# Sync-engine hand-over from the left sweep of adjacency tiles to the right-hand reloads, and the time of the second load of x

A Trainium2 kernel in raw Bass, reviewed for correctness before it was run.

## The reference

~~~python
import numpy as np
import jax
import jax.numpy as jnp
def _softmax(x, axis=-1):
    return jax.nn.softmax(x, axis=axis)
def _gelu(x):
    return jax.nn.gelu(x, approximate=True)
def _silu(x):
    return jax.nn.silu(x)
def _sigmoid(x):
    return jax.nn.sigmoid(x)
def _layernorm(x, axis=-1, eps=1e-05):
    m = jnp.mean(x, axis=axis, keepdims=True)
    v = jnp.var(x, axis=axis, keepdims=True)
    return (x - m) / jnp.sqrt(v + eps)
def _scatter_add(tgt, idx, src, axis=0):
    return tgt.at[idx].add(src)
def _segment_sum(src, seg, n):
    return jax.ops.segment_sum(src, seg, n)
kernel_name = 'mk_adj_preln_d1_adj_r2_1dba7e'
def setup_inputs(seed: int=0):
    np.random.seed(seed)
    _w = jnp.asarray
    def _rec_inputs():
        import jax
        import jax.numpy as jnp
        _gk = jax.random.key(seed)
        x = -0.0002928 + 1 * jax.random.normal(jax.random.fold_in(_gk, 1), (4096, 256), jnp.float32)
        _a = jax.random.bernoulli(jax.random.fold_in(_gk, 2), 0.000488281, (4096, 4096))
        _a = jnp.logical_or(_a, jnp.swapaxes(_a, -1, -2))
        _a = jnp.logical_or(_a, jnp.eye(4096, dtype=bool))
        _af = _a.astype(jnp.float32)
        _af = _af * jax.random.uniform(jax.random.fold_in(_gk, 3), (4096, 4096), jnp.float32, 0.05, 1)
        adj = _af
        return (x, adj)
    x, adj = _rec_inputs()
    def _L0_gnn_setup():
        import jax, jax.numpy as jnp
        import numpy as np
        N = 4096
        DIN = 256
        DOUT = 256
        key = jax.random.key(seed)
        k1, k2, k3 = jax.random.split(key, 3)
        x = jax.random.normal(k1, (N, DIN), dtype=jnp.float32)
        adj = jax.random.uniform(k2, (N, N), dtype=jnp.float32)
        W = jax.random.normal(k3, (DIN, DOUT), dtype=jnp.float32) * (1.0 / np.sqrt(DIN))
        b = jnp.zeros((DOUT,), dtype=jnp.float32)
        return {'x': x, 'adj': adj, 'W': W, 'b': b}
    _L0_gnn_all = _L0_gnn_setup()
    _L0_gnn_in = {k: v for k, v in _L0_gnn_all.items() if k in ('W', 'b')}
    del _L0_gnn_all
    return {'x': x, 'adj': adj, 'L0_gnn_W': _L0_gnn_in['W'], 'L0_gnn_b': _L0_gnn_in['b']}
def reference(x, adj, L0_gnn_W, L0_gnn_b):
    import jax
    import jax.numpy as jnp
    def _L0_gnn_ref(x, adj, W, b):
        import jax, jax.numpy as jnp
        import numpy as np
        N = 4096
        DIN = 256
        DOUT = 256
        rowsum = adj.sum(axis=1)
        d_inv_sqrt = jnp.where(rowsum > 0, rowsum ** (-0.5), 0.0)
        normalized_adj = d_inv_sqrt[:, None] * adj * d_inv_sqrt[None, :]
        support = normalized_adj @ x
        out = support @ W + b
        return jax.nn.relu(out)
    h = jnp.maximum(_layernorm(x, axis=-1), 0.0)
    x = x + _L0_gnn_ref(h, adj, L0_gnn_W, L0_gnn_b)
    return x
_drawn_inputs = setup_inputs
def setup_inputs(seed=0):
    import zlib
    import numpy as np
    out = dict(_drawn_inputs(seed))
    spreads = {'L0_gnn_b': (0.0, 0.1)}
    factors = {}
    for name, (base, spread) in spreads.items():
        noise = np.random.default_rng([zlib.crc32(name.encode()), seed]).standard_normal(out[name].shape)
        drawn = base * np.exp(spread * noise) if base else spread * noise
        out[name] = jnp.asarray(drawn.astype(out[name].dtype))
    for name, factor in factors.items():
        out[name] = (out[name] * factor).astype(out[name].dtype)
    return out
~~~

## The kernel before

This version passed the check below.

~~~python
from contextlib import ExitStack
import numpy as np
import concourse.bass as bass
from concourse import mybir
ALU = mybir.AluOpType
ACT = mybir.ActivationFunctionType
AX = mybir.AxisListType
F32 = mybir.dt.float32
BF16 = mybir.dt.bfloat16
F32R = mybir.dt.float32r
P = 128
QN = 4
R = 32
BANK = 512
DMA = 16
EPS = 1e-5
TINY = float(np.finfo(np.float32).tiny)
def at_least(eng, sem, value):
    if not isinstance(value, int) or value > 0:
        eng.wait_ge(sem, value)
def build(nc, x, adj, w, b, out):
    N, D = x.shape
    SPAN = N // QN
    NT = SPAN // R
    TG = 4
    NS = NT // TG
    GW = TG * R
    KD = D // P
    XP = 4
    XT = NT // XP
    AR = 4
    RING = 4
    SUMMED = 5
    FIRST_TAKES = 12
    QA = QN - 1
    SPLIT = 1
    BUSY = 4
    LAG = 2
    adj_rows = adj.rearrange("(q t r) c -> t r q c", q=QN, r=R)
    x_rows = x.rearrange("(q t r) f -> q r t f", q=QN, r=R)
    out_rows = out.rearrange("(q t r) f -> t q r f", q=QN, r=R)
    def left_groups(T):
        return TG * (T * (T - 1) // 2 + T)
    def left_end(n):
        T, s = divmod(n, TG)
        return left_groups(T) + (s + 1) * T
    def right_groups(T):
        return left_groups(NS) + TG * sum(NS - 1 - u for u in range(T + 1, NS - 1))
    def place(k):
        return (NS - 1 - k // TG) * TG + k % TG
    def group_end(k):
        W, s = divmod(k, TG)
        return left_groups(NS) - TG + s + 1 if W == 0 else right_groups(NS - 1 - W) + (s + 1) * W
    def finished(groups):
        return sum(group_end(k) + LAG <= groups for k in range(NT)) if groups > left_groups(NS) else 0
    loads = []
    for T in reversed(range(NS - 1)):
        rows = 4 if NS - 1 - T <= 2 else 2 if NS - 1 - T <= 4 else 1
        loads += [(T, s, rows) for s in range(0, TG, rows)]
    def load_end(u):
        T, s, rows = loads[u]
        return right_groups(T) + (s + rows) * (NS - 1 - T)
    with ExitStack() as ctx:
        def sb(name, shape, dt=F32):
            return ctx.enter_context(nc.sbuf_tensor(name, shape, dt))
        def ps(name, shape):
            return ctx.enter_context(nc.psum_tensor(name, shape, F32))
        def sem(name):
            return ctx.enter_context(nc.semaphore(name))
        w_sb = sb("w_sb", [P, KD, D])
        b_sb = sb("b_sb", [P, D])
        ident = sb("ident", [P, P])
        same_r = sb("same_r", [P, P])
        own_q = sb("own_q", [P, QN])
        minus_half = sb("minus_half", [P, XT])
        stats = sb("stats", [P, NT, 6])
        mean2 = sb("mean2", [P, XT])
        mean_dif = sb("mean_dif", [P, XT])
        mean_dif2 = sb("mean_dif2", [P, XT])
        m2 = sb("m2", [P, XT])
        m2_eps = sb("m2_eps", [P, XT])
        mean = sb("mean", [P, NT])
        var = sb("var", [P, NT])
        rstd = sb("rstd", [P, NT])
        natural = [sb(f"natural{s}", [P, QN, SPAN]) for s in range(TG)]
        diag = [sb(f"diag{s}", [P, QN, GW]) for s in range(TG)]
        at = [sb(f"at{k}", [P, TG, P]) for k in range(RING)]
        hi = [sb(f"hi{k}", [P, TG, P], F32R) for k in range(RING)]
        lo = [sb(f"lo{k}", [P, TG, P], F32R) for k in range(RING)]
        part_sum = sb("part_sum", [P, NT, QN])
        own_part = sb("own_part", [P, QN])
        row_sum = sb("row_sum", [P, 1])
        row_safe = [sb(f"row_safe{e}", [P, 1]) for e in range(2)]
        row_pos = [sb(f"row_pos{e}", [P, 1]) for e in range(2)]
        row_pow = sb("row_pow", [P, 1])
        d = sb("d", [P, NT])
        G = sb("G", [P, NT, 2, D], F32R)
        acc = sb("acc", [P, NT, D])
        x_again = sb("x_again", [P, TG, D])
        result = [sb(f"result{s}", [P, D]) for s in range(TG)]
        def half(k, i):
            return at[k][:, 2 * i:2 * i + 2, :].rearrange("p t r -> p (t r)")
        centred = [half(j // 2, j % 2) for j in range(AR)]
        hT = [half(2 + j // 2, j % 2) for j in range(AR)]
        hi_total, total = w_sb[:, 0, :], w_sb[:, 1, :]
        junk = [x_again[:, 2 * i:2 * i + 2, :].rearrange("p s f -> p (s f)").bitcast(BF16) for i in range(2)]
        bank = ps("bank", [P, TG, BANK])
        ps_hT = [ps(f"ps_hT{j}", [P, BANK]) for j in range(AR)]
        ps_sum = ps_hT[0:2]
        x_landed = [sem(f"x_landed{c}") for c in range(XP)]
        x_again_landed = [sem(f"x_again_landed{s}") for s in range(TG)]
        w_landed = sem("w_landed")
        b_landed = sem("b_landed")
        consts_made = sem("consts_made")
        stats_step = sem("stats_step")
        mean_ready = sem("mean_ready")
        var_ready = sem("var_ready")
        rstd_ready = sem("rstd_ready")
        centred_ready = sem("centred_ready")
        hT_made = sem("hT_made")
        hT_ready = sem("hT_ready")
        hw_made = sem("hw_made")
        hw_ready = sem("hw_ready")
        natural_landed = [sem(f"natural_landed{s}") for s in range(TG)]
        quarter_summed = sem("quarter_summed")
        last_summed = sem("last_summed")
        diag_copied = sem("diag_copied")
        sum_made = sem("sum_made")
        own_summed = sem("own_summed")
        sum_ready = sem("sum_ready")
        pow_done = sem("pow_done")
        d_ready = sem("d_ready")
        G_ready = sem("G_ready")
        at_ready = sem("at_ready")
        hi_ready = sem("hi_ready")
        lo_ready = sem("lo_ready")
        lo_ready2 = sem("lo_ready2")
        group_used = sem("group_used")
        G_hi_made = sem("G_hi_made")
        acc_saved = sem("acc_saved")
        hi_totalled = sem("hi_totalled")
        bank_taken = sem("bank_taken")
        biased_ready = sem("biased_ready")
        result_ready = sem("result_ready")
        stored = [sem(f"stored{s}") for s in range(TG)]
        pool_step = sem("pool_step")
        block = ctx.enter_context(nc.Block())
        def rows_of(eng, groups):
            if groups and 2 * groups % RING == 0:
                with eng.Fori(0, 2) as h:
                    for e in range(2):
                        yield 2 * h + e, e * groups
            else:
                for s in range(TG):
                    yield s, s * groups
        def right_part(slot, i, T):
            width = (NS - 1 - T) * GW
            flat = natural[slot][:, :, :].rearrange("p q c -> p (q c)")
            return flat[:, i * QN * width:(i + 1) * QN * width].rearrange("p (q c) -> p q c", q=QN)
        @block.sync
        def _(sp):
            for c in range(XP):
                for q in range(QN):
                    sp.dma_start(acc[q * R:(q + 1) * R, c * XT:(c + 1) * XT, :],
                                 x_rows[q, :, c * XT:(c + 1) * XT, :]).then_inc(x_landed[c], DMA)
                if c == 0:
                    sp.dma_start(w_sb[:, :, :], w.rearrange("(k p) n -> p k n", p=P)).then_inc(w_landed, DMA)
            for n in range(NT):
                s = n % TG
                if n >= TG:
                    sp.wait_ge(quarter_summed, QA * (n - TG + 1))
                    sp.wait_ge(last_summed, QA * (n - TG + 1))
                    sp.wait_ge(diag_copied, n - TG + 1)
                    if n >= 2 * TG:
                        sp.wait_ge(at_ready, left_end(n - TG))
                for q in range(QN):
                    sp.dma_start(natural[s][q * R:(q + 1) * R, :, :],
                                 adj_rows[n, :, :, q * SPAN:(q + 1) * SPAN]).then_inc(natural_landed[s], DMA)
            sp.dma_start(b_sb[:, :], b.partition_broadcast(P)).then_inc(b_landed, DMA)
            def load_right(u):
                T, s, rows = loads[u]
                for i in range(rows):
                    for q in range(QN):
                        sp.dma_start(right_part(u % TG, i, T)[q * R:(q + 1) * R],
                                     adj_rows[TG * T + s + i, :, :, q * SPAN + GW * (T + 1):(q + 1) * SPAN]
                                     ).then_inc(natural_landed[u % TG], DMA)
            def load_x(k):
                for q in range(QN):
                    sp.dma_start(x_again[q * R:(q + 1) * R, k % TG, :], x_rows[q, :, place(k), :]).then_inc(
                        x_again_landed[k % TG], DMA)
            def store(k):
                sp.wait_ge(result_ready, k + 1)
                for q in range(QN):
                    sp.dma_start(out_rows[place(k), q], result[k % TG][q * R:(q + 1) * R, :]).then_inc(
                        stored[k % TG], DMA)
                if k + TG < NT:
                    load_x(k + TG)
            sp.wait_ge(quarter_summed, QA * NT)
            sp.wait_ge(last_summed, QA * NT)
            sp.wait_ge(diag_copied, NT)
            for k in range(TG):
                load_x(k)
            k = 0
            for u in range(len(loads)):
                free = left_end(NT - TG + u) if u < TG else load_end(u - TG)
                for k in range(k, finished(free - 1)):
                    store(k)
                k = finished(free - 1)
                sp.wait_ge(at_ready, free)
                load_right(u)
            for k in range(k, NT):
                store(k)
            for s in range(TG):
                sp.wait_ge(stored[s], QN * DMA * (NT // TG))
        @block.scalar
        def _(act):
            def sum_quarter(n, q):
                if q == 0:
                    act.wait_ge(natural_landed[n % TG], QN * DMA * (n // TG + 1))
                if q == 0:
                    at_least(act, quarter_summed, QA * n)
                elif q == 1:
                    at_least(act, last_summed, QA * min(n, SUMMED))
                else:
                    act.wait_ge(quarter_summed, QA * n + q - 1)
                nc.scalar.activation(junk[q % 2], natural[n % TG][:, q, :], ACT.Copy,
                                     accum_out=part_sum[:, n, q:q + 1]).then_inc(
                                         *((quarter_summed, 1) if q < QA else (last_summed, QA)))
            def take_hw(t):
                if t % XT == 0:
                    act.wait_ge(rstd_ready, t // XT + 1)
                act.wait_ge(hw_made, t + 1)
                nc.scalar.activation(acc[:, t, :], bank[:, t % AR, 0:D], ACT.Copy,
                                     scale=rstd[:, t:t + 1]).then_inc(hw_ready, 1)
            def round_group(k):
                act.wait_ge(at_ready, k + 1)
                at_least(act, group_used, k - RING + 1)
                nc.scalar.copy(hi[k % RING][:, :, :], at[k % RING][:, :, :]).then_inc(hi_ready, 1)
            for t in range(FIRST_TAKES):
                take_hw(t)
            for n in range(SUMMED):
                for q in range(QN):
                    take_hw(FIRST_TAKES + QN * n + q)
                    sum_quarter(n, q)
            k = 0
            for n in range(NT):
                T, s = divmod(n, TG)
                quarters = list(range(QA)) if SUMMED <= n + 1 < NT else []
                for g in range(T):
                    round_group(k)
                    k += 1
                    if T >= BUSY and quarters:
                        sum_quarter(n + 1, quarters.pop(0))
                if s == TG - 1:
                    for j in range(TG):
                        round_group(k)
                        k += 1
                for q in quarters:
                    sum_quarter(n + 1, q)
            for k in range(k, right_groups(-1)):
                round_group(k)
        @block.gpsimd
        def _(pool):
            step = [0]
            def then(ins):
                step[0] += 1
                ins.then_inc(pool_step, 1)
                pool.wait_ge(pool_step, step[0])
            then(nc.gpsimd.memset(minus_half[:, :], -0.5))
            then(nc.gpsimd.memset(ident[:, :], 0.0))
            then(nc.gpsimd.memset(same_r[:, :], 0.0))
            then(nc.gpsimd.memset(own_q[:, :], 0.0))
            then(nc.gpsimd.affine_select(out=ident[:, :], in_=ident[:, :], compare_op=ALU.not_equal, fill=1.0,
                                         base=0, pattern=[[-1, P]], channel_multiplier=1))
            for q in range(QN):
                v = same_r[:, :].rearrange("p (a r) -> p a r", a=QN)
                then(nc.gpsimd.affine_select(out=v, in_=v, compare_op=ALU.not_equal, fill=1.0,
                                             base=-q * R, pattern=[[0, QN], [-1, R]], channel_multiplier=1))
                then(nc.gpsimd.memset(own_q[q * R:(q + 1) * R, q:q + 1], 1.0))
            pool.sem_inc(consts_made, 1)
            for c in range(XP):
                pool.wait_ge(var_ready, c + 1)
                nc.gpsimd.tensor_tensor(out=rstd[:, c * XT:(c + 1) * XT], in0=var[:, c * XT:(c + 1) * XT],
                                        in1=minus_half[:, :], op=ALU.pow).then_inc(rstd_ready, 1)
            def subtract(k, slot):
                pool.wait_ge(hi_ready, k + 1)
                at_least(pool, group_used, k - RING + 1)
                nc.gpsimd.tensor_tensor(out=lo[slot][:, SPLIT:, :], in0=at[slot][:, SPLIT:, :],
                                        in1=hi[slot][:, SPLIT:, :].bitcast(F32),
                                        op=ALU.subtract).then_inc(lo_ready2, 1)
            for s in range(TG):
                pool.wait_ge(natural_landed[s], QN * DMA)
                nc.gpsimd.tensor_copy(diag[s][:, :, :], natural[s][:, :, 0:GW]).then_inc(diag_copied, 1)
            for T in range(NS):
                for i, (s, j0) in enumerate(rows_of(pool, T)):
                    n = TG * T + s
                    for g in range(max(T, 1)):
                        if g < T:
                            subtract(left_groups(T) + s * T + g, (j0 + g) % RING)
                        if g == min(1, max(T - 1, 0)):
                            pool.wait_ge(sum_ready, n + 1)
                            nc.gpsimd.tensor_tensor(out=row_pow[:, :], in0=row_safe[i % 2][:, :],
                                                    in1=minus_half[:, 0:1], op=ALU.pow).then_inc(pow_done, 1)
                            pool.wait_ge(pow_done, n + 1)
                            nc.gpsimd.tensor_tensor(out=d[:, bass.ds(n, 1)], in0=row_pow[:, :],
                                                    in1=row_pos[i % 2][:, :], op=ALU.mult).then_inc(d_ready, 1)
                for j in range(TG):
                    subtract(left_groups(T) + TG * T + j, j)
            for T in reversed(range(NS - 1)):
                W = NS - 1 - T
                for s, j0 in rows_of(pool, W):
                    for g in range(W):
                        subtract(right_groups(T) + s * W + g, (j0 + g) % RING)
        @block.vector
        def _(dve):
            def moments(c):
                tiles = slice(c * XT, (c + 1) * XT)
                before = c * (XT + 2)
                dve.wait_ge(x_landed[c], QN * DMA)
                for t in range(c * XT, (c + 1) * XT):
                    nc.vector.bn_stats(stats[:, t, :], acc[:, t, :]).then_inc(stats_step, 1)
                dve.wait_ge(stats_step, before + XT)
                st = stats[:, tiles, :]
                nc.vector.tensor_tensor(out=mean2[:, :], in0=st[:, :, 1], in1=st[:, :, 4], op=ALU.add)
                nc.vector.tensor_tensor(out=mean_dif[:, :], in0=st[:, :, 1], in1=st[:, :, 4], op=ALU.subtract)
                nc.vector.tensor_tensor(out=m2[:, :], in0=st[:, :, 2], in1=st[:, :, 5],
                                        op=ALU.add).then_inc(stats_step, 1)
                dve.wait_ge(stats_step, before + XT + 1)
                nc.vector.tensor_scalar(mean[:, tiles], mean2[:, :], 0.5, None, ALU.mult).then_inc(mean_ready, 1)
                nc.vector.tensor_tensor(out=mean_dif2[:, :], in0=mean_dif[:, :], in1=mean_dif[:, :], op=ALU.mult)
                nc.vector.tensor_scalar(m2_eps[:, :], m2[:, :], 1.0 / D, EPS, ALU.mult,
                                        ALU.add).then_inc(stats_step, 1)
                dve.wait_ge(stats_step, before + XT + 2)
                nc.vector.scalar_tensor_tensor(out=var[:, tiles], in0=mean_dif2[:, :], scalar=0.25,
                                               in1=m2_eps[:, :], op0=ALU.mult, op1=ALU.add).then_inc(var_ready, 1)
            def centre(i):
                for j in range(AR):
                    t = AR * i + j
                    at_least(dve, hT_made, t - AR + 1)
                    nc.vector.tensor_scalar(centred[j], acc[:, t, :], mean[:, bass.ds(t, 1)],
                                            0.0, ALU.subtract, ALU.max).then_inc(centred_ready, 1)
            def move_hT(i):
                for j in range(AR):
                    t = AR * i + j
                    dve.wait_ge(hT_made, t + 1)
                    at_least(dve, hw_made, t - AR + 1)
                    nc.vector.tensor_copy(hT[j], ps_hT[j][:, 0:D]).then_inc(hT_ready, 1)
            moments(0)
            dve.wait_ge(mean_ready, 1)
            centre(0)
            centre(1)
            move_hT(0)
            for c in range(1, XP):
                moments(c)
                dve.wait_ge(mean_ready, c + 1)
                with dve.Fori(c * XT // AR, (c + 1) * XT // AR) as i:
                    centre(i)
                    move_hT(i - 1)
            move_hT(NT // AR - 1)
            def subtract(k):
                slot = k % RING
                dve.wait_ge(hi_ready, k + 1)
                at_least(dve, group_used, k - RING + 1)
                nc.vector.tensor_tensor(out=lo[slot][:, 0:SPLIT, :], in0=at[slot][:, 0:SPLIT, :],
                                        in1=hi[slot][:, 0:SPLIT, :].bitcast(F32),
                                        op=ALU.subtract).then_inc(lo_ready, 1)
            def move(k, src):
                at_least(dve, lo_ready, k - RING + 1)
                at_least(dve, lo_ready2, k - RING + 1)
                nc.vector.transpose(at[k % RING][:, :, :].rearrange("p t (q r) -> p q t r", q=QN),
                                    src.rearrange("p q (t c) -> p q t c", c=R)).then_inc(at_ready, 1)
            def row_sums(n):
                dve.wait_ge(sum_made, n + 1)
                nc.vector.tensor_tensor_reduce(
                    out=own_part[:, :], in0=ps_sum[n % 2][:, 0:QN], in1=own_q[:, :], scale=1.0,
                    scalar=0.0, op0=ALU.mult, op1=ALU.add,
                    accum_out=row_sum[:, :]).then_inc(own_summed, 1)
                dve.wait_ge(own_summed, n + 1)
                at_least(dve, d_ready, n - 1)
                nc.vector.tensor_scalar(row_safe[n % 2][:, :], row_sum[:, :], TINY, None, ALU.max)
                nc.vector.tensor_scalar(row_pos[n % 2][:, :], row_sum[:, :], 0.0, None,
                                        ALU.is_gt).then_inc(sum_ready, 1)
            dve.wait_ge(consts_made, 1)
            dve.wait_ge(hw_ready, NT)
            dve.wait_ge(diag_copied, TG)
            dve.wait_ge(last_summed, QA * SUMMED)
            k = 0
            for n in range(NT):
                T, s = divmod(n, TG)
                if n >= TG:
                    dve.wait_ge(natural_landed[s], QN * DMA * (T + 1))
                    at_least(dve, at_ready, left_groups(T - 1) + TG * (T - 1) + s + 1)
                    nc.vector.tensor_copy(diag[s][:, :, :],
                                          natural[s][:, :, T * GW:(T + 1) * GW]).then_inc(diag_copied, 1)
                if n >= SUMMED:
                    nc.vector.tensor_reduce(out=part_sum[:, n, QA:QN], in_=natural[s][:, QA, :], op=ALU.add,
                                            axis=AX.X).then_inc(last_summed, QA)
                if T >= 1:
                    dve.wait_ge(group_used, left_groups(T) - TG + s + 1)
                    nc.vector.tensor_copy(hi_total, bank[:, s, 0:D]).then_inc(hi_totalled, 1)
                    dve.wait_ge(hi_totalled, n - TG + 1)
                    nc.vector.tensor_tensor(out=acc[:, n - TG, :], in0=hi_total, in1=bank[:, s, D:2 * D],
                                            op=ALU.add).then_inc(acc_saved, 1)
                if T == 0:
                    row_sums(n)
                for g in range(T):
                    move(k, natural[s][:, :, g * GW:(g + 1) * GW])
                    if g > 0 or s > 0 and T >= BUSY:
                        subtract(k - 1)
                    k += 1
                    if g == min(1, T - 1):
                        row_sums(n)
                if 0 < T < BUSY or T and s == TG - 1:
                    subtract(k - 1)
                dve.wait_ge(d_ready, n + 1)
                nc.vector.tensor_scalar(G[:, n, 0, :], acc[:, n, :], d[:, n:n + 1], None,
                                        ALU.mult).then_inc(G_hi_made, 1)
                dve.wait_ge(G_hi_made, n + 1)
                nc.vector.scalar_tensor_tensor(
                    out=G[:, n, 1, :], in0=acc[:, n, :], scalar=d[:, n:n + 1],
                    in1=G[:, n, 0, :].bitcast(F32), op0=ALU.mult, op1=ALU.subtract).then_inc(G_ready, 1)
                if s == TG - 1:
                    for j in range(TG):
                        move(k, diag[j][:, :, :])
                        if j > 0:
                            subtract(k - 1)
                        k += 1
                    subtract(k - 1)
            def finish(k):
                t, s = place(k), k % TG
                dve.wait_ge(group_used, group_end(k))
                if k < TG:
                    nc.vector.tensor_copy(hi_total, bank[:, s, 0:D]).then_inc(hi_totalled, 1)
                else:
                    nc.vector.tensor_tensor(out=hi_total, in0=bank[:, s, 0:D], in1=acc[:, t, :],
                                            op=ALU.add).then_inc(hi_totalled, 1)
                dve.wait_ge(hi_totalled, NT - TG + k + 1)
                nc.vector.tensor_tensor(out=total, in0=bank[:, s, D:2 * D], in1=hi_total,
                                        op=ALU.add).then_inc(bank_taken, 1)
                dve.wait_ge(bank_taken, k + 1)
                at_least(dve, stored[s], QN * DMA * (k // TG))
                nc.vector.scalar_tensor_tensor(out=result[s][:, :], in0=total, scalar=d[:, t:t + 1],
                                               in1=b_sb[:, :], op0=ALU.mult, op1=ALU.add).then_inc(biased_ready, 1)
                dve.wait_ge(biased_ready, k + 1)
                dve.wait_ge(x_again_landed[s], QN * DMA * (k // TG + 1))
                nc.vector.scalar_tensor_tensor(out=result[s][:, :], in0=result[s][:, :], scalar=0.0,
                                               in1=x_again[:, s, :], op0=ALU.max, op1=ALU.add).then_inc(result_ready, 1)
            dve.wait_ge(acc_saved, NT - TG)
            dve.wait_ge(b_landed, DMA)
            landed = [NT // TG] * TG
            for u, (T, s0, rows) in enumerate(loads):
                slot = u % TG
                landed[slot] += rows
                dve.wait_ge(natural_landed[slot], QN * DMA * landed[slot])
                for i in range(rows):
                    for g in range(NS - 1 - T):
                        move(k, right_part(slot, i, T)[:, :, g * GW:(g + 1) * GW])
                        if k > left_groups(NS):
                            subtract(k - 1)
                        k += 1
                        for f in range(finished(k - 1), finished(k)):
                            finish(f)
            subtract(k - 1)
            for f in range(finished(k), NT):
                finish(f)
        @block.tensor
        def _(pe):
            def transpose_rows(i):
                for j in range(AR):
                    t = AR * i + j
                    pe.wait_ge(centred_ready, t + 1)
                    at_least(pe, hT_ready, t - AR + 1)
                    for f in range(KD):
                        last = nc.tensor.transpose(ps_hT[j][:, f * P:(f + 1) * P], centred[j][:, f * P:(f + 1) * P],
                                                   ident[:, :])
                    last.then_inc(hT_made, 1)
            def project(i):
                for j in range(AR):
                    t = AR * i + j
                    pe.wait_ge(hT_ready, t + 1)
                    at_least(pe, hw_ready, t - AR + 1)
                    for f in range(KD):
                        last = nc.tensor.matmul(bank[:, j, 0:D], hT[j][:, f * P:(f + 1) * P], w_sb[:, f, :],
                                                start=(f == 0), stop=(f == KD - 1))
                    last.then_inc(hw_made, 1)
            pe.wait_ge(consts_made, 1)
            pe.wait_ge(w_landed, DMA)
            transpose_rows(0)
            transpose_rows(1)
            project(0)
            with pe.Fori(1, NT // AR - 1) as i:
                transpose_rows(i + 1)
                project(i)
            project(NT // AR - 1)
            def multiply(k, slot, s, g, first, last):
                pe.wait_ge(hi_ready, k + 1)
                for j in range(TG):
                    nc.tensor.matmul(bank[:, s, :], hi[slot][:, j, :],
                                     G[:, g * TG + j, :, :].rearrange("p a f -> p (a f)"),
                                     start=(first and j == 0), stop=False)
                pe.wait_ge(lo_ready, k + 1)
                for j in range(TG):
                    if j == SPLIT:
                        pe.wait_ge(lo_ready2, k + 1)
                    mm = nc.tensor.matmul(bank[:, s, D:2 * D], lo[slot][:, j, :], G[:, g * TG + j, 0, :],
                                          start=False, stop=(last and j == TG - 1))
                mm.then_inc(group_used, 1)
            pe.wait_ge(hw_ready, NT)
            pe.wait_ge(hT_ready, NT)
            for T in range(NS):
                for i, (s, j0) in enumerate(rows_of(pe, T)):
                    n = TG * T + s
                    pe.wait_ge(quarter_summed, QA * (n + 1))
                    pe.wait_ge(last_summed, QA * (n + 1))
                    at_least(pe, own_summed, n - 1)
                    nc.tensor.matmul(ps_sum[i % 2][:, 0:QN], same_r[:, :], part_sum[:, n, :],
                                     start=True, stop=True).then_inc(sum_made, 1)
                    if T >= 1:
                        pe.wait_ge(acc_saved, n - TG + 1)
                    for g in range(T):
                        multiply(left_groups(T) + s * T + g, (j0 + g) % RING, s, g, g == 0, False)
                pe.wait_ge(G_ready, TG * (T + 1))
                for s in range(TG):
                    multiply(left_groups(T) + TG * T + s, s, s, T, T == 0, True)
            for T in reversed(range(NS - 1)):
                W = NS - 1 - T
                for s, j0 in rows_of(pe, W):
                    pe.wait_ge(bank_taken, TG * (W - 1) + s + 1)
                    for g in range(W):
                        multiply(right_groups(T) + s * W + g, (j0 + g) % RING, s, T + 1 + g, g == 0, g == W - 1)
INPUTS = ["x", "adj", "L0_gnn_W", "L0_gnn_b"]
def kernel(**inputs):
    import concourse.bacc as bacc
    from concourse.bass_utils import run_bass_kernel_spmd
    nc = bacc.Bacc("TRN2", target_bir_lowering=False, num_devices=1)
    arrays, args = {}, []
    for name in INPUTS:
        a = np.ascontiguousarray(inputs[name])
        arrays[f"in_{name}"] = a
        args.append(nc.dram_tensor(f"in_{name}", a.shape, mybir.dt.from_np(a.dtype), kind="ExternalInput").ap())
    out = nc.dram_tensor("out", arrays["in_x"].shape, F32, kind="ExternalOutput").ap()
    build(nc, *args, out)
    r = run_bass_kernel_spmd(nc, [arrays], core_ids=[0])
    return r.results[0]["out"]
~~~

## The change

The sync queue used to wait until every one of the 32 row tiles had been summed and its diagonal block copied before it issued any right-hand reload. Now each of the first four reloads has its own waits for the tile that last occupied its own `natural` slot, so the first reloads start while later tiles are still being worked on. The second fetch of x into `x_again`, which shares memory with the row-sum scratch, moves behind the second reload and waits for the last ScalarE row sum. The aim is to have the right-hand data in SBUF when the right sweep begins.

~~~diff
--- before.py
+++ after.py
@@ -194,21 +194,24 @@
                     sp.dma_start(out_rows[place(k), q], result[k % TG][q * R:(q + 1) * R, :]).then_inc(
                         stored[k % TG], DMA)
                 if k + TG < NT:
                     load_x(k + TG)
-            sp.wait_ge(quarter_summed, QA * NT)
-            sp.wait_ge(last_summed, QA * NT)
-            sp.wait_ge(diag_copied, NT)
-            for k in range(TG):
-                load_x(k)
             k = 0
             for u in range(len(loads)):
                 free = left_end(NT - TG + u) if u < TG else load_end(u - TG)
                 for k in range(k, finished(free - 1)):
                     store(k)
                 k = finished(free - 1)
+                if u < TG:
+                    sp.wait_ge(quarter_summed, QA * (NT - TG + u + 1))
+                    sp.wait_ge(last_summed, QA * (NT - TG + u + 1))
+                    sp.wait_ge(diag_copied, NT - TG + u + 1)
                 sp.wait_ge(at_ready, free)
                 load_right(u)
+                if u == 1:
+                    sp.wait_ge(quarter_summed, QA * NT)
+                    for f in range(TG):
+                        load_x(f)
             for k in range(k, NT):
                 store(k)
             for s in range(TG):
                 sp.wait_ge(stored[s], QN * DMA * (NT // TG))
~~~

## The check

The check is the build for the chip, then a run in the instruction-level simulator with its race detector on. The run must end, and the outputs must be finite and agree with the reference within bounds. The ways it can end:

A. it passes
B. a data race: two accesses to the same memory (SBUF, PSUM or DRAM) that nothing orders, a PSUM bank conflict among them
C. a semaphore race: a wait that different increments can meet, or an increment or clear that is not ordered with a wait and can change what the wait sees
D. deadlock or hang: instructions wait on each other for ever, whether the build finds the cycle, the simulator stops, or the run times out
E. NaN or inf turns up in an output or on the way
F. wrong values: finite, but they differ from the reference by more than the check allows
G. a read of memory that was never written or still holds another tile's data, or an access out of bounds
H. the build refuses the kernel: no space, an operand or instruction that the hardware rules do not allow, or a check of the builder such as low-precision accumulation
I. the chip stops the program with an error

## The review, before the run

Constants: NT=32, TG=4, NS=8, QA=3, `left_groups(7)`=112, `left_groups(8)`=144. Only the sync program changes.

**`natural[u]` overwritten by `load_right(u)`, u=0..3.** The slot last held tile 28+u, which has four kinds of reader.
- ScalarE sums quarters 0..2. After tile 28+u, `quarter_summed` is 3·(29+u) = 87, 90, 93, 96. The new wait `QA * (NT - TG + u + 1)` gives the same numbers.
- VectorE reduces quarter 3 and adds QA to `last_summed`. The waits are again 87 to 96.
- VectorE copies the diagonal block. `diag_copied` reaches 29+u, and the wait is `NT - TG + u + 1`, the same.
- VectorE transposes seven groups. `left_end(28+u)` is 119, 126, 133, 140, and `sp.wait_ge(at_ready, free)` still stands before the load.

Pool touches `natural` only for tiles 0..3. No reader is left uncovered. The old DMA writes are also ordered, because ScalarE and VectorE waited for the full landed count before they signalled.

**`natural_landed[u]`.** The new increments go past 512, the count for eight tiles. Every wait for 512 on that slot comes before the `quarter_summed` and `diag_copied` values that sync waits for, so no reload can satisfy an older wait. VectorE's right-sweep waits start from `landed = [NT // TG] * TG` and add `rows`; for u=0 that is 64·12 = 768. The Trainium skill's page "DMA: Bandwidth & Descriptors" says that only the full count shows the data has landed, and each wait here takes the full count.

**`x_again` against `junk`.** This place deserves the least trust. `junk[0]` lies over slots 0 and 1, `junk[1]` over slots 2 and 3, and ScalarE writes both until tile 31. A per-tile wait would race: after `load_right(1)` only 90 is guaranteed by an explicit wait. The code adds `sp.wait_ge(quarter_summed, QA * NT)`, which is 96 and covers every write for q<3. ScalarE writes `junk` for q=3 only when n<SUMMED. Those writes end at `last_summed`=15, and sync has already waited for 90. `last_summed` is therefore not needed again here. The first four `load_x` calls are ordered.

**Progress.** After u=1 sync blocks until `quarter_summed` is 96. ScalarE issues tile 31's quarters inside its n=30 trip, between rounded groups. They need tile 31's natural load, which was issued in the first loop, and ordinary ring progress. VectorE can reach group 144 with no further sync work. Its first `finish` comes at 145 groups and waits on `x_again_landed`, by which time sync is free to issue. The 96 wait at u=1 makes the later 93 and 96 waits immediate, which does no harm. The old program needed 96 before u=0, so the new waits are weaker throughout.

**Ordering formerly inherited through the barrier.** VectorE used to learn through `natural_landed` that all ScalarE sums were over. Nothing it writes in the right sweep relies on that. `at` is guarded by `lo_ready` and `lo_ready2`, `result` by `stored`, and `hi_total`, `total` by VectorE's own counters. PE waits for `part_sum` by itself.

**Loop variables.** For u<4, `free - 1` is at most 139, which does not exceed 144, so `finished` returns 0 and no store is issued. `k` stays 0. The inner loop uses `f`, so it does not disturb `k`. `load_x(f)` fills places 28..31, the same as before.

**Later reloads.** For u≥4 the code is as it was: u=4 waits for `at_ready` 148 (`load_end(0)`), after VectorE has passed its 768 wait on slot 0. `store(k)` still waits for `result_ready` before it refills an `x_again` slot.

**Shapes, space, numerics.** No buffer, access pattern, dtype or arithmetic order changes, so build limits and values stay those of the version that passed.

A 94%, B 2%, C 1%, D 1%, E 0.3%, F 0.7%, G 0.5%, H 0.3%, I 0.2%.

Forecast: A.

## The result

The version passed the check.

## Which parts matter

Each of these was run through the same check:

- the change without its part at lines 198 to 202 (from `sp.wait_ge(quarter_summed, QA * NT)`) of the kernel before: failed with a data race ("RaceCondition: Single-core race (core 0) / WRITE(x_again) without proper synchronization with prior op READ(x_again) which is DVE instruction #720, but this WRITE is only synchronized with DVE instructions through #684. The current op is SDMA packets on HWDGE queue of SP (qSPDynamicHW) engines 0,1,2,3,4,5,6,7,8,9,10,11,12,13,14,15 (#194 on engine 0). / Prior Instruction I-4735 : DVE TensorScalarPtr wait:S[x_again_landed0]>=64 out=[dt.float32@result0_set:[[256, 128], [1, 256]]] in=[dt.float32@result0_set:[[256, 128], [1, 256]], 0, dt.float32@x_again_set:[")
- the change without its part at lines 209 to 211 (from `sp.wait_ge(at_ready, free)`) of the kernel before: deadlocked ("DeadlockException: Deadlock detected! / simulate(): machine quiescent with 17 timeline(s) still parked — deadlock: /   core 0 I-1446: parked on SemWait { wait: SyncWait { sync_type: semaphore, id: 133, ant_name: Some("at_ready"), wait_mode: sem_ge_imm, wait_value: Some(146), wait_reg: None }, receive_overhead_ns: 4 }")

## Why

The change replaces one barrier with four narrower waits and moves the first four `load_x` calls. Three places carry it.

**The natural slots.** Slot u last held tile 28+u. Before `load_right(u)`, sync waits for four things:
- `quarter_summed` at 87, 90, 93, 96 covers ScalarE's quarter sums.
- `last_summed` at the same values covers VectorE's quarter-3 reduce.
- `diag_copied` at 29+u covers the diagonal copy.
- `sp.wait_ge(at_ready, free)` with 119, 126, 133, 140 covers the transposes.

An index one tile lower would stop naming the slot's last tile. That slip was not run.

**The semaphore of each slot.** The reload's increments begin only after every reader has passed 512. Slot 0 then reaches 768 once all 16 DMAs have landed. The next reload of slot 0, at u=4, waits for `at_ready` 148, so no later DMA can fill that count early.

**`x_again`, which is also `junk`.** At u=1 the waits before the reload reach `quarter_summed` 90 and `at_ready` 126. ScalarE sums tile 31 in its n=30 trip, one quarter after rounding each of groups 126, 127 and 128, and rounding group 126 needs `at_ready` 127. So tile 31's scratch writes may still lie ahead. `sp.wait_ge(quarter_summed, QA * NT)` closes this, because 96 is the last quarter that ScalarE sums of the last tile. Leaving out that line alone was not run.

**The run that kept lines 198 to 202.** It still had the old `load_x` loop, so slots 0 to 3 were loaded twice. The reader named waits for `x_again_landed0` at 64, which is `finish(0)`. The write has no `result_ready` wait behind it, unlike the `load_x(4)` in `store(0)`.

The DMA count agrees. Sync issues 16 for x, 1 for w, 128 natural and 1 for b. Then come 16 for the early `load_x` calls and 16 for each of `load_right(0)` and `load_right(1)`. That makes 194, so number 194 counted from zero is the first DMA of the second `load_x(0)`. This takes each DMA as one entry on engine 0. The run shows that the move must be a move and not a copy; it does not show that the old barrier was wrong.

**The run without the part at lines 209 to 211.** Its deadlock is what follows if the `u == 1` block is missing and the first four loads are never issued.
- In VectorE's order, `finish(0)` follows the 145th `move` and precedes the 146th, because `finished(144)` is 0 and `finished(145)` is 3.
- `finish(0)` waits for 64 on `x_again_landed[0]`.
- In sync's order, the first load left for that slot is `load_x(4)`, which stands inside `store(0)` behind `result_ready` 1. `finish(0)` gives that value only after its own wait.
- ScalarE's `round_group(145)` then waits for `at_ready` 146, the value printed. Sync never asks for 146; its values run 140, 148.

**Progress in the full version.** Sync blocks at u=1 for 96. Tile 31's natural load is already issued, and VectorE needs nothing more from sync up to its 144th move. Reload 0 and the `x_again` loads are issued before `finish(0)` can depend on sync's later work.

**Not settled.** No run leaves out the `if u < TG` waits alone. For the ScalarE sums, `at_ready` may already imply much: the move of group k waits for `lo_ready` four groups back, and that follows rounding on ScalarE. No timing is shown either.

## On a chip

The pass does not show that the earlier reloads save time on a chip; nothing shown measures it. For correctness, the Trainium skill's page "DMA: Bandwidth & Descriptors" says that only the full completion count proves the data landed, and that DMAs sharing a semaphore can fill a lower count early. By the code, each reload's wait takes the full count with no later load of that slot in flight, but no chip run is shown.

## The review in hindsight

The forecast was right. The deciding step was the one on `x_again`: the review saw that `junk` lies over the same bytes, that after `load_right(1)` "only 90 is guaranteed" by an explicit wait, and that the wait for 96 covers the rest. The statement that the first `finish` "comes at 145 groups and waits on `x_again_landed`" is borne out by the deadlock run, which stopped with a wait for `at_ready` 146.

One remark is loose. The 96 wait makes "the later 93 and 96 waits immediate" for `quarter_summed`, and at u=2 for `last_summed` and `diag_copied` as well, since ScalarE's last quarter follows `at_ready` 129, which comes after VectorE's reduce and diagonal copy of tile 30; at u=3 the waits for `last_summed` 96 and `diag_copied` 32 can still hold sync. This does not touch the conclusion.

The review also did not say that the removal of the old `load_x` loop is as necessary as the new one. A second issue would write slots that `finish` reads with nothing in between, and it would count `x_again_landed` twice.

## What to carry to other kernels

When a barrier is split into per-buffer waits, list what else leaned on it. Memory shared under another name, such as `x_again` and `junk`, needs its own check that every earlier writer and reader of those bytes has finished, not just those of the slot in hand. When a load is moved, check that it is issued exactly once: issued twice it raced with the reader here, and the run with the part after the reload left out stopped in a deadlock. Check also that the first consumer can be reached without work that the issuing queue does later.
